# A change to a kernel

A Trainium2 kernel in raw Bass. Each change is traced through the code before it is run; then its result is given, and at the end why.

## The inputs

From the reference program:

~~~python
kernel_name = 'mk_flamingo_gated_d2_seqx_r8_daa9d4'
~~~

The reference program's inputs, by name, type and shape:

~~~text
x: float32 [16, 64, 256]
ctx_2048: float32 [16, 64, 256]
g_xattn: float32 [2]
g_ffn: float32 [2]
L0_xattn_ln_w: float32 [256]
L0_xattn_ln_b: float32 [256]
L0_xattn_wq: float32 [2048, 256]
L0_xattn_wq_scale: float32 []
L0_xattn_q_in_scale: float32 [256]
L0_xattn_wqx: float32 [2048, 256]
L0_xattn_wqx_scale: float32 []
L0_xattn_qx_in_scale: float32 [256]
L0_xattn_wk: float32 [1024, 256]
L0_xattn_wk_scale: float32 []
L0_xattn_k_in_scale: float32 [256]
L0_xattn_wv: float32 [1024, 256]
L0_xattn_wv_scale: float32 []
L0_xattn_v_in_scale: float32 [256]
L0_xattn_w_kv_x: float32 [2048, 256]
L0_xattn_qln_w: float32 [128]
L0_xattn_qln_b: float32 [128]
L0_xattn_kln_w: float32 [128]
L0_xattn_kln_b: float32 [128]
L0_xattn_qxln_w: float32 [128]
L0_xattn_qxln_b: float32 [128]
L0_xattn_kxln_w: float32 [128]
L0_xattn_kxln_b: float32 [128]
L0_xattn_wproj: float32 [256, 4096]
L0_xattn_proj_w_scale: float32 []
L0_xattn_proj_in_scale: float32 []
L0_xattn_proj_smooth: float32 [4096]
L0_ffn_router_w: float32 [32, 256]
L0_ffn_w_gate: float32 [32, 256, 96]
L0_ffn_w_up: float32 [32, 256, 96]
L0_ffn_w_down: float32 [32, 96, 256]
L1_xattn_gamma: float32 []
L1_ffn_gate_W_packed: int32 [2048, 128]
L1_ffn_gate_scales: float32 [2048, 8]
L1_ffn_up_W_packed: int32 [2048, 128]
L1_ffn_up_scales: float32 [2048, 8]
L1_ffn_down_W_packed: int32 [256, 1024]
L1_ffn_down_scales: float32 [256, 64]
~~~

## The kernel

This version passes the check below. Parts that the changes do not touch are left out, as marked.

~~~python
from contextlib import ExitStack
import numpy as np
import concourse.bass as bass
from concourse import mybir
ALU = mybir.AluOpType
ACT = mybir.ActivationFunctionType
AX = mybir.AxisListType
F32 = mybir.dt.float32
F32R = mybir.dt.float32r
BF16 = mybir.dt.bfloat16
U16 = mybir.dt.uint16
FP8 = mybir.dt.float8e4
I32 = mybir.dt.int32
P = 128
BATCH, SEQ, HID = 16, 64, 256
TOKENS = BATCH * SEQ
TILES = TOKENS // P
CH = HID // P
HEADS, GROUPS, HD = 16, 8, 128
HPG = HEADS // GROUPS
EPS = 1e-5
# ... lines 22 to 26 left out
STEPS = 8
LOW_PIECE = 384
# ... lines 29 to 34 left out
def row_stats(nc, dve, x, stats, mv, stats_out, s0, ready=None, halves=(0, 1)):
    for f in halves:
        for n in range(4 * f, 4 * f + 4):
            if ready is not None:
                dve.wait_ge(*ready(n))
            nc.vector.bn_stats(stats[:, n, :], x[:, n, :]).then_inc(stats_out, 1)
        for n in range(4 * f, 4 * f + 4):
            dve.wait_ge(stats_out, s0 + 4 * f + n + 1)
            nc.vector.bn_aggr(mv[:, n, :], stats[:, n, :]).then_inc(stats_out, 1)
def row_rstd(nc, pool, mv, rstd, half_neg, stats_in, s0, chain, c0, halves=(0, 1), twice=False):
    for f in halves:
        cols = slice(4 * f, 4 * f + 4)
# ... lines 47 to 51 left out
def row_scale(nc, dve, x, h, mv, rstd, rstd_in, d0, done, halves=(0, 1)):
    for n in range(4 * halves[0], 4 * halves[-1] + 4):
        if n % 4 == 0:
            dve.wait_ge(rstd_in, d0 + 2 * (n // 4) + 2)
        nc.vector.tensor_scalar(h[:, n, :], x[:, n, :], mv[:, n, 0:1], rstd[:, n:n + 1],
                                ALU.subtract, ALU.mult).then_inc(done, 1)
# ... lines 58 to 63 left out
def gated_attention(nc, k, a):
    x, ident, vec, ps = k.x, k.ident, k.vec, k.ps
    with ExitStack() as st:
        sb = lambda name, shape, dt: st.enter_context(nc.sbuf_tensor(name, shape, dt))
        sem = lambda name: st.enter_context(nc.semaphore(name))
        ctx_in = sb("ctx_in", [P, CH, TOKENS], F32)
        h_rows = sb("h_rows", [P, TILES, HID], F32)
        stats = sb("stats", [P, TILES, 6], F32)
        mv = sb("mv", [P, TILES, 2], F32)
# ... lines 73 to 97 left out
        rstd = sb("rstd6", [P, 2, 6], F32)
# ... lines 99 to 116 left out
        PROJ, S_BANK, PT_BANK, CAT_BANK = 0, 4, 5, 6
# ... lines 118 to 124 left out
        LAST_BANKS = (4, 5, 2, 3)
# ... lines 126 to 154 left out
        def _(pe):
            mm = nc.tensor.matmul
            def project(h, i):
                n, par = 4 * h + i, h // 2 % 2
                first, tokens = PROJ + 2 * (i % 2), slice((4 * (h % 2) + i) * P, (4 * (h % 2) + i) * P + P)
# ... lines 160 to 179 left out
            def turn_tile(h, i):
                n, bank = 4 * h + i, PROJ + 2 * (i % 2)
# ... lines 182 to 305 left out
        def _(act):
# ... lines 307 to 318 left out
            def squares(h, i):
# ... lines 320 to 324 left out
                for j in range(6):
                    bank = PROJ + 2 * (i % 2) + j // 4
# ... lines 327 to 344 left out
            def take(u, r):
                if u > 0:
                    act.wait_ge(s["catq_ready"], 2 * (u - 1) + r + 1)
                for j in range(2):
                    act.wait_ge(s["pv_ready"], 4 * u + 2 * r + j + 1)
                    dst = y16[:, r].rearrange("p h (q b s) -> p b q h s", q=4, b=2)[:, j]
# ... lines 351 to 489 left out
        def _(dve):
# ... lines 491 to 508 left out
            def centre_weights(g, c):
                dve.wait_ge(s["wt_summed"], CH * g + c + 1)
                rows = w_in[:, c, 0:CENTRED * P].rearrange("p (b d) -> p b d", b=CENTRED)
                nc.vector.scalar_tensor_tensor(rows, w_mean[:, c, :].unsqueeze(2).broadcast_to([P, CENTRED, HD]), -1.0 / HD, rows,
                                               ALU.mult, ALU.add).then_inc(s["wt_centred"], 1)
            def weights_low(g, c):
                dve.wait_ge(s["wt_hi_done"], CH * g + c + 1)
                for cols, kind in W_BLOCKS[g % 2]:
                    low, high = wt_lo[:, g % 2, c, cols], wt_hi[:, g % 2, c, cols].bitcast(F32)
# ... lines 518 to 523 left out
            def output_weights_low(g):
                dve.wait_ge(s["wp_hi_done"], g + 1)
                nc.vector.tensor_tensor(wp_lo[:].rearrange("p f o -> p (f o)"), wp_in[:].rearrange("p f o -> p (f o)"),
                                        wp_hi[:].rearrange("p f o -> p (f o)").bitcast(F32), ALU.subtract).then_inc(s["wp_lo_done"], 1)
            def normalise(h, i):
                n, bank = 4 * h + i, PROJ + 2 * (i % 2)
# ... lines 530 to 536 left out
            def queries(h, i):
                t, kind = 4 * (h % 2) + i, h // 2 % 2
                dve.wait_ge(s["tq_ready"], 4 * h + i + 1)
                nc.vector.tensor_scalar(qT[:, 2 * t:2 * t + 2].rearrange("p b h s -> p h b s"),
                                        ps[:, PROJ + 2 * (i % 2), :].rearrange("p (h b s) -> p h b s", h=2 * HPG, b=2),
                                        vec[:, V_HLN + 2 * kind:V_HLN + 2 * kind + 1],
                                        vec[:, V_HLN + 2 * kind + 1:V_HLN + 2 * kind + 2], ALU.mult, ALU.add).then_inc(s["tq_copied"], 1)
            def shift(u, r):
# ... lines 545 to 550 left out
                nc.vector.tensor_tensor(probs[:, r], scores, mx[:, r, :].unsqueeze(2).broadcast_to([P, 8, SEQ]),
                                        ALU.subtract).then_inc(s["shifted"], 1)
            def totals(u, r):
                dve.wait_ge(s["exp_done"], 2 * u + r + 1)
                nc.vector.tensor_reduce(total[:, r, :], probs[:, r], AX.X, ALU.add).then_inc(s["total_done"], 1)
# ... lines 556 to 570 left out
            def add_outputs(u, j):
# ... lines 572 to 574 left out
                nc.vector.tensor_tensor(rows, rows, ps[:, out_bank(u) + j, :], ALU.add).then_inc(s["out_added"], 1)
            def add_to_rows(first, count):
                rows = x[:, first:first + count, :].rearrange("p t o -> p (t o)")
                nc.vector.scalar_tensor_tensor(rows, acc[:, first:first + count, :].rearrange("p t o -> p (t o)"), out_scale[:, 0:1],
                                               rows, ALU.mult, ALU.add).then_inc(s["acc_scaled"], 1)
            def tail():
                half = TILES // 2
                totals(LAST - 1, 1)
                nc.vector.tensor_scalar(out_scale[:], vec[:, S_PW:S_PW + 1], vec[:, S_PI:S_PI + 1], k.gain[:, 0:1],
                                        ALU.mult, ALU.mult).then_inc(s["fin_step"], 1)
# ... lines 585 to 658 left out
            for t in range(4):
                nc.vector.tensor_scalar(w_scale[:, CH * t:CH * t + CH], vec[:, V_IN + CH * t:V_IN + CH * t + CH],
                                        vec[:, S_WQ + t:S_WQ + t + 1], None, ALU.mult).then_inc(s["params_ready"], 1)
# ... lines 662 to 673 left out
class TurnedNorm:
    def __init__(self, nc, k, st, name, interleaved):
        sb = lambda n, shape, dt: st.enter_context(nc.sbuf_tensor(name + n, shape, dt))
        sem = lambda n: st.enter_context(nc.semaphore(name + n))
        self.nc, self.k, self.interleaved = nc, k, interleaved
        self.h = sb("h", [P, TILES, HID], F32)
        self.stats = sb("stats", [P, TILES, 6], F32)
        self.mv = sb("mv", [P, TILES, 2], F32)
        self.rstd = sb("rstd", [P, TILES], F32)
        self.stats_done, self.rstd_step, self.normed, self.turned, self.high, self.low = [
            sem(n) for n in ("stats_done", "rstd_step", "row_normed", "rows_turned", "h_high", "h_low")]
    def vector_stats(self, dve, halves=(0, 1)):
        row_stats(self.nc, dve, self.k.x, self.stats, self.mv, self.stats_done, 0, halves=halves)
    def gpsimd(self, pool, halves=(0, 1)):
        row_rstd(self.nc, pool, self.mv, self.rstd, self.k.half_neg, self.stats_done, 0, self.rstd_step, 0, halves)
    def vector_rows(self, dve, halves=(0, 1)):
        row_scale(self.nc, dve, self.k.x, self.h, self.mv, self.rstd, self.rstd_step, 0, self.normed, halves)
    def vector_low(self, dve):
        nc, k = self.nc, self.k
        for j in range(2 * CH):
            half, c = divmod(j, CH)
            cols = slice(half * 512, half * 512 + 512)
            dve.wait_ge(self.high, j + 1)
            nc.vector.tensor_tensor(k.hT_lo[:, c, cols], k.ps[:, j, :], k.hT_hi[:, c, cols].bitcast(F32), ALU.subtract
                                    ).then_inc(self.low, 1)
    def tensor(self, pe):
        nc, k = self.nc, self.k
        for j in range(2 * CH):
# ... lines 702 to 709 left out
            last.then_inc(self.turned, 1)
    def scalar(self, act):
        nc, k = self.nc, self.k
        for j in range(2 * CH):
            half, c = divmod(j, CH)
            act.wait_ge(self.turned, j + 1)
            nc.scalar.copy(k.hT_hi[:, c, half * 512:half * 512 + 512], k.ps[:, j, :]).then_inc(self.high, 1)
C_HEADS, C_DIM, C_PARTS = 8, 8, 4
C_ROWS = C_DIM * C_PARTS
C_GROUP = P // C_ROWS
class Context:
    def __init__(self, nc, k, a, st):
        sb = lambda n, shape, dt: st.enter_context(nc.sbuf_tensor("context_" + n, shape, dt))
        self.nc, self.k, self.a = nc, k, a
        self.rows = sb("rows", [P, TILES, HID], F32)
        self.split = sb("split", [P, BATCH, HID], F32R)
        self.turned = sb("turned", [P, CH, TOKENS], F32)
# ... lines 727 to 732 left out
        self.gain = sb("gain", [P, 1], F32)
        self.gain_ready = st.enter_context(nc.semaphore("context_gain_ready"))
        self.values_scaled = st.enter_context(nc.semaphore("context_values_scaled"))
        self.rows_in, self.spread_arrived, self.minus_arrived, self.turned_in, self.high, self.zeroed = [
            st.enter_context(nc.semaphore("context_" + n))
            for n in ("rows_in", "spread_arrived", "minus_arrived", "turned_in", "high", "zeroed")]
    def sync(self, sp):
# ... lines 740 to 743 left out
        sp.dma_start(self.turned[:], a["ctxT"]).then_inc(self.turned_in, 16)
# ... lines 745 to 752 left out
    def vector(self, dve, par):
        dve.wait_ge(self.high, par + 1)
        split_low(self.nc, self.split, self.rows, 0, TILES, None, (par,))
    def vector_gain(self, dve):
        k = self.k
        self.nc.vector.tensor_scalar(self.gain[:], k.vec[:, S_GAMMA:S_GAMMA + 1], k.gain[:, 1:2], None, ALU.mult).then_inc(self.gain_ready, 1)
    def scalar_values(self, act):
# ... lines 760 to 762 left out
        self.nc.scalar.activation(flat, flat, ACT.Copy, scale=self.gain[:, 0:1]).then_inc(self.values_scaled, 1)
# ... lines 764 to 768 left out
        for par in range(2):
# ... lines 770 to 772 left out
def split_high(copy, split, rows, first, last, done, pars=(0, 1)):
    for par in pars:
        dst = split[0:64].rearrange("p (n b) f -> p n b f", b=2)[:, first:last, par]
        copy(dst, rows[64 * par:64 * par + 64, first:last]).then_inc(done, 1)
def split_low(nc, split, rows, first, last, done, pars=(0, 1)):
    for par in pars:
        pairs = split[:].rearrange("p (n b) f -> p n b f", b=2)[:, first:last, par]
        low = nc.vector.tensor_tensor(pairs[64:128], rows[64 * par:64 * par + 64, first:last], pairs[0:64].bitcast(F32), ALU.subtract)
        if done is not None:
            low.then_inc(done, 1)
class Router:
    def __init__(self, nc, k, a, st):
        sb = lambda n, shape, dt: st.enter_context(nc.sbuf_tensor("route_" + n, shape, dt))
        self.nc, self.k, self.a = nc, k, a
        E = EXPERTS
# ... lines 788 to 798 left out
        self.merge_in, self.merged, self.by_expert_ready, self.rows_stored = [
            st.enter_context(nc.semaphore("route_" + n)) for n in ("merge_in", "merged", "by_expert_ready", "rows_stored")]
# ... lines 801 to 812 left out
    def tensor_merge(self, pe):
        E = EXPERTS
# ... lines 815 to 819 left out
    def scalar_by_expert(self, act):
        act.wait_ge(self.merged, 1)
        self.nc.scalar.copy(self.by_expert[:], self.k.ps[0:2 * EXPERTS, 3, :]).then_inc(self.by_expert_ready, 1)
    def tensor_logits(self, pe):
# ... lines 824 to 826 left out
        for j, (c, left) in enumerate(steps):
            for q in range(P // E):
                tiles = left[:, c, :].bitcast(F32).rearrange("p (t q n) -> p q t n", t=2, q=P // E)[:, q]
# ... lines 830 to 843 left out
    def scalar_quarters(self, act):
        act.wait_ge(self.quarters_ready, 1)
        self.nc.scalar.copy(self.quarters[:], self.k.ps[:, 3, 0:HID]).then_inc(self.quarters_copied, 1)
    def scalar_exponent(self, act):
        act.wait_ge(self.shifted, 1)
        self.nc.scalar.activation(self.probs[:], self.probs[:], ACT.Exp).then_inc(self.exp_done, 1)
    def scalar_copy(self, act):
        act.wait_ge(self.rw_turned, 1)
        self.nc.scalar.copy(self.k.rwT[:], self.k.ps[0:3 * EXPERTS, 2, :].bitcast(BF16)).then_inc(self.rw_copied, 1)
    def vector_ident(self, dve):
        nc = self.nc
        nc.vector.tensor_copy(self.ident16[:], self.k.ident[:]).then_inc(self.parts_ready, 1)
    def vector_choose(self, dve):
# ... lines 857 to 866 left out
        nc.vector.tensor_tensor(probs[:], logits, over(col[:]), ALU.subtract).then_inc(self.shifted, 1)
# ... lines 868 to 889 left out
class FourBitWeights:
    WALL = 6 * 2 * P
    def __init__(self, nc, k, a, st):
        sb = lambda n, shape, dt: st.enter_context(nc.sbuf_tensor("ffn_" + n, shape, dt))
# ... lines 894 to 939 left out
        self.turn.vector_stats(dve, halves=(0,))
    def vector_ahead(self, dve, x_done):
        nc, turn, half = self.nc, self.turn, TILES // 2
        turn.vector_rows(dve, halves=(0,))
        dve.wait_ge(x_done, TILES - 1)
        for n in range(half, TILES - 1):
            nc.vector.bn_stats(turn.stats[:, n, :], turn.k.x[:, n, :]).then_inc(turn.stats_done, 1)
        for n in range(half, TILES - 1):
            dve.wait_ge(turn.stats_done, 2 * half + n - half + 1)
            nc.vector.bn_aggr(turn.mv[:, n, :], turn.stats[:, n, :]).then_inc(turn.stats_done, 1)
    def vector_last_stats(self, dve):
        nc, turn, n = self.nc, self.turn, TILES - 1
        nc.vector.bn_stats(turn.stats[:, n, :], turn.k.x[:, n, :]).then_inc(turn.stats_done, 1)
        dve.wait_ge(turn.stats_done, 2 * TILES - 1)
        nc.vector.bn_aggr(turn.mv[:, n, :], turn.stats[:, n, :]).then_inc(turn.stats_done, 1)
    def scalar_ahead(self, act):
        act.wait_ge(self.s["w_ready"], 2)
        act.wait_ge(self.s["w_hi_done"], 1)
        self.nc.scalar.copy(self.w_hi[:, 1, :], self.w_all[:, 1, :]).then_inc(self.s["w_hi_done"], 1)
    def gpsimd_high(self, pool, pieces):
        if 0 in pieces:
            pool.wait_ge(self.s["w_ready"], 1)
        for n in pieces:
            cols = slice(n * LOW_PIECE, n * LOW_PIECE + LOW_PIECE)
# ... lines 964 to 966 left out
    def gpsimd_low(self, pool, pieces):
        pool.wait_ge(self.s["w_hi_done"], 1)
        for n in pieces:
            cols = slice(n * LOW_PIECE, n * LOW_PIECE + LOW_PIECE)
# ... lines 971 to 975 left out
        self.turn.gpsimd(pool, halves=(0,))
def gated_mlp(nc, k, a, name, moe, gain):
    NBLK = 3 if moe else 2
    STEPS = 8
    WG, WD = NBLK * P, NBLK * HID
    WALL = 2 * CH * WG + WD
    ps, x, ident = k.ps, k.x, k.ident
    func = ACT.Silu if moe else ACT.Gelu_apprx_tanh
    G_BANK, U_BANK, R_BANK, OUT = 0, 1, 2, 4
    with ExitStack() as st:
        sb = lambda n, shape, dt: st.enter_context(nc.sbuf_tensor(name + n, shape, dt))
        sem = lambda n: st.enter_context(nc.semaphore(name + n))
# ... lines 988 to 1000 left out
        outT = k.channel.outT if moe else sb("outT", [P, CH, TOKENS], F32)
        turn = TurnedNorm(nc, k, st, name, interleaved=False) if moe else k.ffn.turn
        router = Router(nc, k, a, st) if moe else None
        s = {n: sem(n) for n in ("pick_in", "shares_in0", "shares_in1", "shares_in2", "zeroed", "g_ready", "act_done", "u_ready",
                                 "gated", "r_ready", "inner_done", "in_hi_done", "in_lo_done", "d_done", "stored")}
        s.update(k.channel.ends if moe else {n: sem(n) for n in ("out_copied", "turned", "x_updated")})
        s.update({n: sem(n) for n in ("w_in0", "w_in1", "w_hi_done", "w_lo_done")} if moe else k.ffn.s)
        block = st.enter_context(nc.Block())
        used = "gated" if moe else "inner_done"
        HALF = TILES // 2
# ... lines 1011 to 1025 left out
        def _(sp):
# ... lines 1027 to 1033 left out
            def load_shares(j, b, blk, free):
                n = NBLK * b + blk
                slot = share_slot(j, n)
                if free and slot < 2:
                    sp.wait_ge(s["inner_done"], 2 * NBLK * 2 * j + 2 * n - 2)
# ... lines 1039 to 1072 left out
            if not moe:
                out_rows = k.out.rearrange("b s d -> (b s) d").rearrange("(n p) d -> p n d", p=P)
                for q in range(TILES // 2):
                    sp.wait_ge(s["x_updated"], q + 1)
# ... lines 1077 to 1079 left out
        def _(pool):
            nc.gpsimd.memset(zero[:], 0.0).then_inc(s["zeroed"], 1)
            def low(j, b, free):
                pool.wait_ge(s["w_hi_done"], 2 * j + b + 1)
                for piece in range(0, WALL, LOW_PIECE):
                    cols = slice(piece, piece + LOW_PIECE)
# ... lines 1086 to 1101 left out
        def _(pe):
# ... lines 1103 to 1108 left out
            def half_block(j, b, p, first=False):
# ... lines 1110 to 1113 left out
                for sem_free, sem_ready, bank, base in (("act_done", "g_ready", G_BANK, 0), (used, "u_ready", U_BANK, CH * WG)):
# ... lines 1115 to 1132 left out
            def down(j, b, p):
# ... lines 1134 to 1140 left out
                last.then_inc(s["d_done"], 1)
            def turn_out(half):
                for o in range(CH):
                    pe.wait_ge(s["out_copied"], CH * half + o + 1)
                    for t in range(HALF * half, HALF * half + HALF):
                        last = nc.tensor.transpose(ps[:, turned_bank(t // 2), (t % 2) * HID + o * P:(t % 2) * HID + o * P + P],
                                                   outT[:, o, t * P:t * P + P], ident[:])
                        if o == CH - 1 and t % 2:
                            last.then_inc(s["turned"], 1)
# ... lines 1150 to 1172 left out
        def _(act):
            def high(j, b, free):
# ... lines 1175 to 1178 left out
                if free:
                    act.wait_ge(s["d_done"], 2 * NBLK * (2 * j + b - 1))
                nc.scalar.copy(w_hi[:, b, :], w_all[:, b, :]).then_inc(s["w_hi_done"], 1)
# ... lines 1182 to 1187 left out
            def inner_high(j, b, p, first):
                v = at(j, b, p)
                act.wait_ge(s["inner_done"], v + 1)
                if not first:
                    act.wait_ge(s["d_done"], v - 1)
                nc.scalar.copy(in_hi[:, p % 2, :], inner[:, p % 2, :]).then_inc(s["in_hi_done"], 1)
            def out_copy(half):
                act.wait_ge(s["d_done"], at(STEPS // 2 - 1, 1, NBLK * (half + 1)))
                for o in range(CH):
                    nc.scalar.copy(outT[:, o, half * 512:half * 512 + 512], ps[:, OUT + 2 * o + half, :]).then_inc(s["out_copied"], 1)
            def steps(j, first):
                for b in range(2):
                    for blk in range(NBLK):
                        for half in range(2):
# ... lines 1202 to 1220 left out
                            if n == 2 * NBLK + 1 and not (isinstance(j, int) and j == STEPS // 2 - 1):
                                high(j + 1, 0, True)
            if moe:
                turn.scalar(act)
                high(0, 0, False)
                router.scalar_quarters(act)
                router.scalar_exponent(act)
            else:
                turn.scalar(act)
            steps(0, True)
            with act.Fori(1, STEPS // 2 - 1) as j:
                steps(j, False)
# ... lines 1233 to 1240 stand in the diff
                dve.wait_ge(s["turned"], q + 1)
                rows = x[:, 2 * q:2 * q + 2, :].rearrange("p t o -> p (t o)")
                nc.vector.scalar_tensor_tensor(rows, ps[:, turned_bank(q), :], k.gain[:, gain:gain + 1], rows, ALU.mult, ALU.add
                                               ).then_inc(s["x_updated"], 1)
            def unit(j, b, p, first):
                v, (blk, half) = at(j, b, p), blocks(j, b)[p]
                last_step = isinstance(j, int) and (j, b) == (STEPS // 2 - 1, 1)
                dve.wait_ge(s["act_done"], v + 1)
                dve.wait_ge(s["u_ready"], v + 1)
                if not first:
                    dve.wait_ge(s["in_lo_done"], v - 1)
                if moe:
                    nc.vector.tensor_tensor(act_g[:, p % 2, :], act_g[:, p % 2, :], ps[:, U_BANK, :], ALU.mult).then_inc(s["gated"], 1)
# ... lines 1254 to 1257 left out
                    else:
                        n = NBLK * b + blk
                        slot = share_slot(j, n)
                        dve.wait_ge(s[f"shares_in{slot}"], 32 if slot == 2 else 32 * (NBLK * j + n // 2 + 1 - (2 if slot == 0 else 1)))
                        share = shares[:, slot, half * 512:half * 512 + 512]
                    nc.vector.tensor_tensor(inner[:, p % 2, :], act_g[:, p % 2, :], share, ALU.mult).then_inc(s["inner_done"], 1)
                else:
                    nc.vector.tensor_tensor(inner[:, p % 2, :], act_g[:, p % 2, :], ps[:, U_BANK, :], ALU.mult).then_inc(s["inner_done"], 1)
# ... lines 1266 to 1272 stand in the diff
                if turns_first_half(j, b, p):
# ... lines 1274 to 1279 stand in the diff
                        for half in range(2):
                            n = (b * NBLK + blk) * 2 + half
                            unit(j, b, n - 2 * NBLK * b, first and n < 2)
                            if moe and first and n in (4, 8):
                                k.context.vector(dve, n // 4 - 1)
                            if not moe and not (isinstance(j, int) and j == STEPS // 2 - 1) and n % (2 * NBLK) > 0:
                                for step in range(2 * (n % (2 * NBLK)) - 2, 2 * (n % (2 * NBLK))):
                                    k.ffn.unpack(dve, j + 1, b, step, True)
            if moe:
# ... lines 1289 to 1291 left out
                turn.vector_rows(dve)
                turn.vector_low(dve)
                router.vector_choose(dve)
            else:
                k.ffn.vector_last_stats(dve)
                turn.vector_rows(dve, halves=(1,))
                turn.vector_low(dve)
            steps(0, True)
            with dve.Fori(1, STEPS // 2 - 1) as j:
# ... lines 1301 to 1307 stand in the diff
class ChannelRows:
    HALF = TILES // 2
    def __init__(self, nc, k, st):
        sb = lambda n, shape, dt: st.enter_context(nc.sbuf_tensor("rows_" + n, shape, dt))
        sem = lambda n: st.enter_context(nc.semaphore("rows_" + n))
        self.nc, self.k = nc, k
        self.outT = sb("outT", [P, CH, TOKENS], F32)
        self.h = sb("h", [P, TILES, HID], F32)
        self.stats = sb("stats", [P, TILES, 6], F32)
        self.mv = sb("mv", [P, TILES, 2], F32)
# ... lines 1318 to 1324 stand in the diff
            self.nc.vector.bn_stats(self.stats[:, n, :], self.k.x[:, n, :]).then_inc(self.s["stats_done"], 1)
    def vector_means(self, dve):
        for n in range(self.HALF):
            dve.wait_ge(self.s["stats_done"], n + 1)
# ... lines 1329 to 1363 stand in the diff
    k.channel = ChannelRows(nc, k, k.context_stack)
    with ExitStack() as st:
        sb = lambda n, shape, dt: st.enter_context(nc.sbuf_tensor("moe_" + n, shape, dt))
        k.hT_hi = sb("hT_hi", [P, CH, TOKENS], F32R)
        k.hT_lo = sb("hT_lo", [P, CH, TOKENS], F32R)
        k.rwT = sb("rwT", [3 * EXPERTS, TOKENS], BF16)
        gated_mlp(nc, k, a, "moe_", moe=True, gain=2)
def nvfp4_mlp(nc, k, a):
    with ExitStack() as st:
        sb = lambda n, shape, dt: st.enter_context(nc.sbuf_tensor("ffn_" + n, shape, dt))
        k.hT_hi = sb("hT_hi", [P, CH, TOKENS], F32R)
        k.hT_lo = sb("hT_lo", [P, CH, TOKENS], F32R)
        gated_mlp(nc, k, a, "ffn_", moe=False, gain=3)
    k.late_stack.close()
    k.context_stack.close()
def channel_attention(nc, k, a):
    x, ident, vec, ps = k.x, k.ident, k.vec, k.ps
    k.late_stack = ExitStack()
    k.ffn = FourBitWeights(nc, k, a, k.late_stack)
    with ExitStack() as st:
        sb = lambda name, shape, dt: st.enter_context(nc.sbuf_tensor("ca_" + name, shape, dt))
        sem = lambda name: st.enter_context(nc.semaphore("ca_" + name))
        h, split = k.channel.h, k.channel.split
        c_split, cT = k.context.split, k.context.turned
        spread, minus, mx, vmask = k.context.spread, k.context.minus, k.context.mx, k.context.vmask
        qk_rows = sb("qk_rows", [P, 3, 2, 2, HID], F32R)
        mT = sb("mT", [P, 2, HID], F32R)
        probs = sb("probs", [P, C_HEADS, 512], F32)
        turned = sb("turned", [P, 2, HID], F32)
# ... lines 1393 to 1409 stand in the diff
            b_use["rows", b, group] = len(b_use)
        for b in range(BATCH):
            for kind, what in (("rows", 0), ("head", 0), ("head", 1), ("head", 2), ("head", 3), ("head", 4), ("head", 5),
                               ("rows", 1), ("head", 6), ("head", 7)):
                if kind == "head":
                    b_use[kind, b, what] = len(b_use)
                elif b + 2 < BATCH:
                    b_use[kind, b + 2, what] = len(b_use)
        def cut(head):
            group, j = divmod(head, C_GROUP)
            return group, slice(C_ROWS * j, C_ROWS * j + C_ROWS)
        def scale_rows(engine, b, t):
            to, rows = slice(64 * (b % 2), 64 * (b % 2) + 64), slice(64 * t, 64 * t + 64)
            dst = weighed[to, :].rearrange("p (b r t d) -> p t b r d", r=2, t=2, d=C_DIM)[:, t]
            src = turned[rows, b % 2].rearrange("p (b h r d) -> p h b r d", h=2, r=2, d=C_DIM)[:, 0]
            return engine.tensor_tensor(dst, src, inv[rows, b % 2].unsqueeze(3).broadcast_to([64, HID // 32, 2, C_DIM]), ALU.mult)
# ... lines 1426 to 1430 left out
        def _(pe):
            mm = nc.tensor.matmul
            def replicate(b, group):
                n = b_use["rows", b, group]
                if n >= 3:
                    pe.wait_ge(s["b_taken"], n - 2)
                if 2 <= b < 2 * FIRST_TILES and group == 0:
# ... lines 1438 to 1443 stand in the diff
                last.then_inc(s["b_ready"], 1)
            def row_scores(b, pair):
                n = a_use(b, pair)
                if pair % 2 == 0:
                    pe.wait_ge(s["b_taken"], b_use["rows", b, pair // 2] + 1)
                if n >= 2:
                    pe.wait_ge(s["a_taken"], n - 1)
                for qt in range(CH):
                    for e in range(2):
                        group, rows = cut(2 * pair + e)
# ... lines 1454 to 1459 stand in the diff
                for qt in range(CH):
                    last = nc.tensor.transpose(ps[:, A_BANK + 2 * (n % 2), qt * P:qt * P + P], mx[:, qt, :], ident[:])
                last.then_inc(s["a_ready"], 1)
            def column_scores(b, pair):
                n = b_use["head", b, 2 * pair]
                if pair == 0:
                    pe.wait_ge(s["a_taken"], a_use(b, TURN) + 1)
                for e in range(2):
                    pe.wait_ge(s["b_taken"], n + e - 2)
                    group, rows = cut(2 * pair + e)
                    mm(ps[:, B_BANK + (n + e) % 3, :].rearrange("p (c n) -> p c n", c=CH), minus[rows, group, :],
                       mT[rows, b % 2, :].unsqueeze(1).broadcast_to([C_ROWS, CH, HID]), start=True, stop=False)
                for c in range(CH):
                    for e in range(2):
                        group, rows = cut(2 * pair + e)
                        last = mm(ps[:, B_BANK + (n + e) % 3, c * HID:c * HID + HID], qk_rows[rows, b % 3, group, 1, c * P:c * P + P],
                                  qk_rows[rows, b % 3, group, 0, :], start=False, stop=(c == CH - 1))
                        if c == CH - 1:
                            last.then_inc(s["b_ready"], 1)
            def spare(count):
                for _ in range(count):
                    mm(ps[:, OUT_BANK, HID:2 * HID], spread[:, 0, :], c_split[:, 0, :], start=False, stop=False, skip_group_check=True)
            def weigh(b, turn):
                pe.wait_ge(s["b_taken"], b_use["head", b, 4 * turn + 3] + 1)
                if turn == 0:
                    pe.wait_ge(s["values_set"], b + 1)
                    if b > 0:
                        pe.wait_ge(s["out_taken"], b)
                for c in range(CH):
                    for quarter in range(4):
                        t, e = divmod(quarter, 2)
                        last = mm(ps[32 * quarter:32 * quarter + 32, OUT_BANK, 0:HID], vmask[:, b % 2, c, 2 * turn + t + 4 * e, :],
                                  probs[:, 4 * turn + quarter, c * HID:c * HID + HID],
                                  start=(turn == 0 and c == 0), stop=(turn == 1 and c == CH - 1))
# ... lines 1494 to 1509 stand in the diff
                if b + 2 < BATCH:
                    replicate(b + 2, 0)
                if b + 1 < BATCH:
                    row_scores(b + 1, 1)
                column_scores(b, 0)
                if b > 0:
                    weigh(b - 1, 1)
                else:
                    spare(4)
                if b + 1 < BATCH:
                    row_scores(b + 1, 2)
# ... lines 1521 to 1528 stand in the diff
                if b + 2 < BATCH:
                    replicate(b + 2, 1)
                weigh(b, 0)
                if b == 0:
                    spare(6)
                column_scores(b, 3)
                if b + 1 < BATCH:
                    turn_maxima(b + 1)
                if b + 2 < BATCH:
                    row_scores(b + 2, 0)
            weigh(BATCH - 1, 1)
        @block.scalar
        def _(act):
            def take_rows(b, group):
                n = b_use["rows", b, group]
                act.wait_ge(s["b_ready"], n + 1)
                nc.scalar.copy(qk_rows[:, b % 3, group].rearrange("p w n -> p (w n)"), ps[:, B_BANK + n % 3, :]).then_inc(s["b_taken"], 1)
            def exponent(b, head):
                n = b_use["head", b, head]
                act.wait_ge(s["b_ready"], n + 1)
                if b > 0 and head % 4 == 0:
# ... lines 1550 to 1561 stand in the diff
                for head in range(6):
                    exponent(b, head)
                if b + 2 < BATCH:
                    take_rows(b + 2, 1)
                for head in range(6, C_HEADS):
                    exponent(b, head)
            k.ffn.scalar_ahead(act)
        @block.gpsimd
        def _(pool):
            def values(b):
                if b >= 2:
                    pool.wait_ge(s["pv_done"], 2 * (b - 1))
# ... lines 1574 to 1578 left out
                last.then_inc(s["values_set"], 1)
            def scale_values(b):
                pool.wait_ge(s["inverted"], b + 1)
                pool.wait_ge(s["values_set"], min(b + 3, BATCH))
                if b >= 2:
                    pool.wait_ge(s["turned_back"], b // 2)
                for t in range(2):
                    scale_rows(nc.gpsimd, b, t).then_inc(s["scaled"], 1)
                    pool.wait_ge(s["scaled"], 2 * b + t + 1)
            def add_values(i):
# ... lines 1589 to 1612 stand in the diff
                    k.ffn.gpsimd_low(pool, range(2 * (b - 11), 2 * (b - 11) + 2))
            add_values(TILES - 2)
            scale_values(BATCH - 2)
            k.ffn.gpsimd_ahead(pool)
        @block.vector
        def _(dve):
            def maxima(b, pair):
                n = a_use(b, pair)
                dve.wait_ge(s["a_ready"], n + 1)
                group, j = divmod(2 * pair, C_GROUP)
                dst = mx[:].rearrange("p q (j r) -> p j q r", j=C_GROUP)[:, j:j + 2, :, group]
# ... lines 1624 to 1629 stand in the diff
                nc.vector.tensor_copy(mT[:, b % 2], ps[:, A_BANK + 2 * (n % 2), 0:HID]).then_inc(s["a_taken"], 1)
            def turn_values(b):
                dve.wait_ge(s["pv_done"], 2 * (b + 1))
                if b >= 2:
                    dve.wait_ge(s["scaled"], 2 * (b - 1))
                nc.vector.transpose(turned[:, b % 2], ps[:, OUT_BANK, 0:HID]).then_inc(s["out_taken"], 1)
            def invert(b):
                dve.wait_ge(s["out_taken"], b + 1)
                nc.vector.reciprocal(inv[:, b % 2], turned[:, b % 2].rearrange("p (b r) -> p b r", r=32)[:, :, 2 * C_DIM:2 * C_DIM + 2]
                                     ).then_inc(s["inverted"], 1)
            def last_scale(b):
                dve.wait_ge(s["inverted"], b + 1)
                for t in range(2):
                    scale_rows(nc.vector, b, t).then_inc(s["scaled"], 1)
            def turn_back(i):
                dve.wait_ge(s["scaled"], 4 * i + 4)
                if i > 0:
                    dve.wait_ge(s["weighed"], i)
                nc.vector.transpose(part[:], weighed[:]).then_inc(s["turned_back"], 1)
# ... lines 1649 to 1663 stand in the diff
                if b + 1 < BATCH:
                    maxima(b + 1, 1)
                if b > 2 and b % 2 == 1:
# ... lines 1667 to 1672 stand in the diff
                    turn_values(b - 1)
                if b + 1 < BATCH:
# ... lines 1675 to 1684 stand in the diff
                if b + 2 < BATCH:
                    maxima(b + 2, 0)
            k.ffn.vector_ahead(dve, s["weighed"])
            turn_values(BATCH - 1)
            invert(BATCH - 1)
            last_scale(BATCH - 1)
            turn_back(TILES - 1)
# ... lines 1692 to 1696 left out
        sb = lambda name, shape, dt: ctx.enter_context(nc.sbuf_tensor(name, shape, dt))
        k.x = sb("x_rows", [P, TILES, HID], F32)
        k.ident = sb("ident", [P, P], F32)
        k.vec = sb("vec", [P, N_VEC], F32)
        k.gain = sb("gain", [P, 4], F32)
        k.eps = sb("eps", [P, 8], F32)
        k.half_neg = sb("half_neg", [P, 8], F32)
        k.ps = ctx.enter_context(nc.psum_tensor("ps", [P, 8, 512], F32))
# ... lines 1705 to 1718 left out
def lay_out(inputs):
# ... lines 1720 to 1729 left out
    head, product, channel = row // C_ROWS, row // C_DIM % C_PARTS, row % C_DIM
    spread = np.zeros((P, 2, 2, P), np.float32)
    for group in range(2):
# ... lines 1733 to 1737 left out
    for group in range(2):
# ... lines 1739 to 1745 left out
    rows = np.arange(EXPERTS * EXPERT_ROWS) // EXPERT_ROWS
# ... lines 1747 to 1767 left out
~~~

## The check

Each version is built for the chip and then run in the instruction-level simulator with its race detector on. The run must end, and the outputs must be finite and agree with the reference within bounds. A version can fail by a data race, a semaphore race, a deadlock, NaN or inf, wrong values, a read of memory that it has not written, or a refusal by the build. The simulator fills memory that was never written with NaN and refuses most reads of bytes that still belong to an earlier tile.

## Change 1, to the kernel above

~~~diff
--- before.py
+++ after.py
@@ -1233,8 +1233,11 @@
             steps(STEPS // 2 - 1, False)
             inner_high(STEPS // 2 - 1, 1, 2 * NBLK - 1, False)
             if moe:
-                k.channel.scalar_high(act, 0)
-            out_copy(1)
+                for t in range(2):
+                    k.channel.scalar_high(act, t)
+                act.wait_ge(s["d_done"], 2 * NBLK * STEPS)
+            else:
+                out_copy(1)
         @block.vector
         def _(dve):
             def update_rows(q):
@@ -1266,7 +1269,7 @@
                 if turns_first_half(j, b, p):
                     update_rows(0)
                 if moe and last_step and p == NBLK + 2:
-                    k.channel.vector_means(dve)
+                    k.channel.vector_scale(dve, (0, 1))
                 dve.wait_ge(s["in_hi_done"], v + 1)
                 nc.vector.tensor_tensor(in_lo[:, p % 2, :], inner[:, p % 2, :], in_hi[:, p % 2, :].bitcast(F32), ALU.subtract
                                         ).then_inc(s["in_lo_done"], 1)
@@ -1274,6 +1277,7 @@
                     update_rows(1)
                     if moe:
                         k.channel.vector_stats(dve)
+                        k.channel.vector_means(dve)
             def steps(j, first):
                 for b in range(2):
                     for blk in range(NBLK):
@@ -1301,7 +1305,8 @@
                 steps(j, False)
             steps(STEPS // 2 - 1, False)
             if moe:
-                k.channel.vector_rows(dve)
+                k.channel.vector_low(dve, 0)
+                k.channel.vector_scale(dve, (2, 3))
             else:
                 for q in range(HALF // 2, TILES // 2):
                     update_rows(q)
@@ -1318,7 +1323,7 @@
         self.rstd = sb("rstd", [P, TILES], F32)
         self.split = sb("split", [P, BATCH, HID], F32R)
         self.ends = {n: sem(n) for n in ("out_copied", "turned", "x_updated")}
-        self.s = {n: sem(n) for n in ("stats_done", "rstd_step", "row_normed", "h_high", "h_low")}
+        self.s = {n: sem(n) for n in ("stats_done", "rstd_step", "row_normed", "h_high", "h_low", "rest_high", "rest_low")}
     def vector_stats(self, dve):
         for n in range(self.HALF):
             dve.wait_ge(self.ends["x_updated"], n // 2 + 1)
@@ -1329,35 +1334,65 @@
             self.nc.vector.bn_aggr(self.mv[:, n, :], self.stats[:, n, :]).then_inc(self.s["stats_done"], 1)
     def gpsimd_rstd(self, pool, half):
         row_rstd(self.nc, pool, self.mv, self.rstd, self.k.half_neg, self.s["stats_done"], 0, self.s["rstd_step"], 0, (half,))
-    def vector_rows(self, dve):
-        row_scale(self.nc, dve, self.k.x, self.h, self.mv, self.rstd, self.s["rstd_step"], 0, self.s["row_normed"], (0,))
-        self.vector_low(dve, 0)
+    def vector_scale(self, dve, tiles):
+        dve.wait_ge(self.s["rstd_step"], 2)
+        for n in tiles:
+            self.nc.vector.tensor_scalar(self.h[:, n, :], self.k.x[:, n, :], self.mv[:, n, 0:1], self.rstd[:, n:n + 1],
+                                         ALU.subtract, ALU.mult).then_inc(self.s["row_normed"], 1)
     def scalar_high(self, act, t):
         act.wait_ge(self.s["row_normed"], t + 1)
         split_high(self.nc.scalar.copy, self.split, self.h, t, t + 1, self.s["h_high"])
     def vector_low(self, dve, t):
         dve.wait_ge(self.s["h_high"], 2 * t + 2)
         split_low(self.nc, self.split, self.h, t, t + 1, self.s["h_low"])
-    def vector_last_stats(self, dve):
-        row_stats(self.nc, dve, self.k.x, self.stats, self.mv, self.s["stats_done"], 0,
-                  ready=lambda n: (self.ends["x_updated"], n // 2 + 1), halves=(1,))
-    def vector_last_rows(self, dve):
-        row_scale(self.nc, dve, self.k.x, self.h, self.mv, self.rstd, self.s["rstd_step"], 0, self.s["row_normed"], (1,))
-    def tensor_last(self, pe, banks):
-        for q, bank in enumerate(banks):
-            for o in range(CH):
-                pe.wait_ge(self.ends["out_copied"], CH + o + 1)
-                for t in range(2):
-                    tile = self.HALF + 2 * q + t
-                    last = self.nc.tensor.transpose(self.k.ps[:, bank, t * HID + o * P:t * HID + o * P + P],
-                                                    self.outT[:, o, tile * P:tile * P + P], self.k.ident[:])
-            last.then_inc(self.ends["turned"], 1)
-    def vector_last_update(self, dve, banks):
-        for q, bank in enumerate(banks):
-            dve.wait_ge(self.ends["turned"], self.HALF // 2 + q + 1)
-            rows = self.k.x[:, self.HALF + 2 * q:self.HALF + 2 * q + 2, :].rearrange("p t o -> p (t o)")
-            self.nc.vector.scalar_tensor_tensor(rows, self.k.ps[:, bank, :], self.k.gain[:, 2:3], rows, ALU.mult, ALU.add
-                                                ).then_inc(self.ends["x_updated"], 1)
+    def scalar_last(self, act, o):
+        bank = 4 + 2 * o + 1
+        self.nc.scalar.copy(self.outT[:, o, 512:TOKENS], self.k.ps[:, bank, :]).then_inc(self.ends["out_copied"], 1)
+    def tensor_pair(self, pe, q, bank):
+        pe.wait_ge(self.ends["out_copied"], 2 * CH)
+        for o in range(CH):
+            for t in range(2):
+                tile = 2 * q + t
+                last = self.nc.tensor.transpose(self.k.ps[:, bank, t * HID + o * P:t * HID + o * P + P],
+                                                self.outT[:, o, tile * P:tile * P + P], self.k.ident[:])
+        return last
+    def vector_pair(self, q, bank):
+        rows = self.k.x[:, 2 * q:2 * q + 2, :].rearrange("p t o -> p (t o)")
+        return self.nc.vector.scalar_tensor_tensor(rows, self.k.ps[:, bank, :], self.k.gain[:, 2:3], rows, ALU.mult, ALU.add)
+    def pair_stats(self, dve, q):
+        before = 4 * q
+        for n in range(2):
+            self.nc.vector.bn_stats(self.stats[:, 2 * q + n, :], self.k.x[:, 2 * q + n, :]).then_inc(self.s["stats_done"], 1)
+        for n in range(2):
+            dve.wait_ge(self.s["stats_done"], before + n + 1)
+            self.nc.vector.bn_aggr(self.mv[:, 2 * q + n, :], self.stats[:, 2 * q + n, :]).then_inc(self.s["stats_done"], 1)
+    def pair_rstd(self, pool, q):
+        nc, cols, before = self.nc, slice(2 * q, 2 * q + 2), 2 * q - 2
+        pool.wait_ge(self.s["stats_done"], 4 * q + 4)
+        nc.gpsimd.tensor_scalar(self.rstd[:, cols], self.mv[:, cols, 1], 1.0, EPS, ALU.mult, ALU.add).then_inc(self.s["rstd_step"], 1)
+        pool.wait_ge(self.s["rstd_step"], before + 1)
+        nc.gpsimd.tensor_tensor(self.rstd[:, cols], self.rstd[:, cols], self.k.half_neg[:, cols], ALU.pow).then_inc(self.s["rstd_step"], 1)
+    def pair_scale(self, pool, q):
+        pool.wait_ge(self.s["rstd_step"], 2 * q)
+        for n in (2 * q, 2 * q + 1):
+            self.nc.gpsimd.tensor_scalar(self.h[:, n, :], self.k.x[:, n, :], self.mv[:, n, 0:1], self.rstd[:, n:n + 1],
+                                         ALU.subtract, ALU.mult).then_inc(self.s["row_normed"], 1)
+    def turned_pair(self, q, par):
+        return self.split[:].rearrange("p (n b) f -> p n b f", b=2)[:, 2 * q:2 * q + 2, par]
+    def pair_high(self, pool, q, before):
+        pool.wait_ge(self.s["row_normed"], 2 * q + 2)
+        for n, (par, to) in enumerate(((0, 0), (1, 0), (1, 64))):
+            pool.wait_ge(*(before if n == 0 else (self.s["rest_high"], 3 * q - 3 + n)))
+            self.nc.gpsimd.tensor_copy(self.turned_pair(q, par)[to:to + 64], self.h[64 * par:64 * par + 64, 2 * q:2 * q + 2]
+                                       ).then_inc(self.s["rest_high"], 1)
+        pool.wait_ge(self.s["rest_high"], 3 * q)
+    def pair_low(self, pool, q, before):
+        pool.wait_ge(*before)
+        for par in range(2):
+            high = self.turned_pair(q, par)[64 * par:64 * par + 64]
+            self.nc.gpsimd.tensor_tensor(self.turned_pair(q, par)[64:128], self.h[64 * par:64 * par + 64, 2 * q:2 * q + 2],
+                                         high.bitcast(F32), ALU.subtract).then_inc(self.s["rest_low"], 1)
+            pool.wait_ge(self.s["rest_low"], 2 * q - 1 + par)
 def mixture_of_experts(nc, k, a):
     k.context_stack = ExitStack()
     k.context = Context(nc, k, a, k.context_stack)
@@ -1393,17 +1428,18 @@
         inv = sb("inv", [P, 2, HID // 32, 2], F32)
         weighed = sb("weighed", [P, HID], F32)
         part = sb("part", [P, HID], F32)
-        s = {n: sem(n) for n in ("rest_high", "rest_low",
-                                 "a_ready", "a_taken", "b_ready", "b_taken", "pv_done", "values_set",
+        table = sb("table", [P, 1], F32)
+        s = {n: sem(n) for n in ("a_ready", "a_taken", "b_ready", "b_taken", "pv_done", "values_set",
                                  "out_taken", "inverted", "scaled", "turned_back", "weighed")}
         s.update(k.channel.s)
         A_BANK, B_BANK, OUT_BANK = 0, 4, 7
-        LAST_BANKS = (OUT_BANK, B_BANK + 2)
         PAIRS = C_HEADS // 2
         FIRST_TILES = 2
         block = st.enter_context(nc.Block())
         def a_use(b, what):
-            return (PAIRS + 1) * b + what
+            return (PAIRS + 1) * b + what + ((b, what) >= (1, 3)) + ((b, what) >= (2, 3))
+        def rows_use(q):
+            return a_use(q - 1, 2) + 1
         TURN = PAIRS
         b_use = {}
         for b, group in ((0, 0), (0, 1), (1, 0), (1, 1)):
@@ -1438,6 +1474,8 @@
                     pe.wait_ge(s["h_low"], b // 2 * 2 + 2)
                 elif b >= 2 * FIRST_TILES and group == 0 and b % 4 == 0:
                     pe.wait_ge(s["rest_low"], b // 2)
+                if (b, group) == (0, 1):
+                    pe.wait_ge(k.channel.ends["out_copied"], CH + 1)
                 for which, src in enumerate((split, c_split)):
                     last = mm(ps[:, B_BANK + n % 3, which * HID:which * HID + HID], spread[:, 2 * group + which, :], src[:, b, :],
                               start=True, stop=True)
@@ -1454,6 +1492,10 @@
                         last = mm(ps[:, A_BANK + 2 * (n % 2) + e, qt * HID:qt * HID + HID], qk_rows[rows, b % 3, group, 0, qt * P:qt * P + P],
                                   qk_rows[rows, b % 3, group, 1, :], start=True, stop=True)
                 last.then_inc(s["a_ready"], 1)
+            def turn_rows(q):
+                n = rows_use(q)
+                pe.wait_ge(s["a_taken"], n - 1)
+                k.channel.tensor_pair(pe, q, A_BANK + 2 * (n % 2)).then_inc(s["a_ready"], 1)
             def turn_maxima(b):
                 n = a_use(b, TURN)
                 pe.wait_ge(s["a_taken"], n)
@@ -1494,16 +1536,16 @@
                 last.then_inc(s["pv_done"], 1)
             pe.wait_ge(s["h_low"], 2)
             replicate(0, 0)
+            row_scores(0, 0)
+            row_scores(0, 1)
             replicate(0, 1)
-            k.channel.tensor_last(pe, LAST_BANKS)
-            row_scores(0, 0)
-            pe.wait_ge(k.channel.ends["x_updated"], TILES // 2)
             replicate(1, 0)
-            row_scores(0, 1)
+            row_scores(0, 2)
             replicate(1, 1)
-            for pair in range(2, PAIRS):
-                row_scores(0, pair)
-                spare(5)
+            pe.wait_ge(k.channel.ends["out_copied"], 2 * CH)
+            spare(4)
+            row_scores(0, 3)
+            spare(6)
             turn_maxima(0)
             row_scores(1, 0)
             for b in range(BATCH):
@@ -1521,8 +1563,8 @@
                 if b == 0:
                     spare(4)
                 column_scores(b, 1)
-                if b == 0:
-                    spare(4)
+                if b < 2:
+                    turn_rows(b + 2)
                 if b + 1 < BATCH:
                     row_scores(b + 1, 3)
                 column_scores(b, 2)
@@ -1550,12 +1592,13 @@
                     act.wait_ge(s["pv_done"], 2 * (b - 1) + head // 4 + 1)
                 nc.scalar.activation(probs[:, head, :], ps[:, B_BANK + n % 3, :], ACT.Exp, scale=float(C_DIM) ** -0.5
                                      ).then_inc(s["b_taken"], 1)
-            for b in range(2):
-                for group in range(2):
-                    take_rows(b, group)
-                    if (b, group) == (0, 0):
-                        for t in range(1, FIRST_TILES):
-                            k.channel.scalar_high(act, t)
+            take_rows(0, 0)
+            k.channel.scalar_last(act, 0)
+            take_rows(0, 1)
+            take_rows(1, 0)
+            k.channel.scalar_last(act, 1)
+            take_rows(1, 1)
+            nc.scalar.activation(table[:], k.eps[:, 0:1], ACT.Exp)
             for b in range(BATCH):
                 if b + 2 < BATCH:
                     take_rows(b + 2, 0)
@@ -1589,24 +1632,22 @@
                 pool.wait_ge(s["turned_back"], i + 1)
                 nc.gpsimd.tensor_tensor(x[:, i, :], x[:, i, :], part[:], ALU.add).then_inc(s["weighed"], 1)
                 pool.wait_ge(s["weighed"], i + 1)
-            def rest_high(first, last, n0):
-                pool.wait_ge(s["row_normed"], last)
-                for par in range(2):
-                    pool.wait_ge(*((s["values_set"], 2) if n0 + par == 0 else (s["rest_high"], n0 + par)))
-                    dst = split[0:64].rearrange("p (n b) f -> p n b f", b=2)[:, first:last, par]
-                    nc.gpsimd.tensor_copy(dst, h[64 * par:64 * par + 64, first:last]).then_inc(s["rest_high"], 1)
             pool.wait_ge(k.context.values_scaled, 1)
             values(0)
             values(1)
-            k.channel.gpsimd_rstd(pool, 1)
-            rest_high(FIRST_TILES, TILES // 2, 0)
-            rest_high(TILES // 2, TILES, 2)
-            pool.wait_ge(s["rest_high"], 4)
+            k.channel.pair_high(pool, 1, (s["values_set"], 2))
+            k.channel.pair_low(pool, 1, (s["rest_high"], 3))
             for b in range(2, BATCH):
                 values(b)
                 if b > 2 and b % 2 == 0:
                     add_values(b // 2 - 2)
                 scale_values(b - 2)
+                if b in (3, 5):
+                    k.channel.pair_rstd(pool, (b + 1) // 2)
+                    k.channel.pair_scale(pool, (b + 1) // 2)
+                    k.channel.pair_high(pool, (b + 1) // 2, (s["row_normed"], b + 3))
+                if b in (4, 6):
+                    k.channel.pair_low(pool, b // 2, (s["scaled"], 2 * (b - 2) + 2))
                 if 9 <= b <= 10:
                     k.ffn.gpsimd_high(pool, range(2 * (b - 9), 2 * (b - 9) + 2))
                 if 11 <= b <= 12:
@@ -1624,6 +1665,13 @@
                 bank = A_BANK + 2 * (n % 2)
                 nc.vector.tensor_reduce(dst, ps[:, bank:bank + 2, :].rearrange("p e (q l) -> p e q l", q=CH), AX.X, ALU.max
                                         ).then_inc(s["a_taken"], 1)
+            def update_rows(q):
+                n = rows_use(q)
+                dve.wait_ge(s["a_ready"], n + 1)
+                k.channel.vector_pair(q, A_BANK + 2 * (n % 2)).then_inc(s["a_taken"], 1)
+            def row_stats_of(q):
+                dve.wait_ge(s["a_taken"], rows_use(q) + 1)
+                k.channel.pair_stats(dve, q)
             def take_maxima(b):
                 n = a_use(b, TURN)
                 dve.wait_ge(s["a_ready"], n + 1)
@@ -1649,15 +1697,9 @@
             def last_add(i):
                 dve.wait_ge(s["turned_back"], i + 1)
                 nc.vector.tensor_tensor(x[:, i, :], x[:, i, :], part[:], ALU.add).then_inc(s["weighed"], 1)
-            k.channel.vector_last_update(dve, LAST_BANKS)
-            maxima(0, 0)
-            k.channel.vector_last_stats(dve)
-            maxima(0, 1)
-            for t in range(1, FIRST_TILES):
-                k.channel.vector_low(dve, t)
-            maxima(0, 2)
-            k.channel.vector_last_rows(dve)
-            maxima(0, 3)
+            k.channel.vector_low(dve, 1)
+            for pair in range(PAIRS):
+                maxima(0, pair)
             take_maxima(0)
             maxima(1, 0)
             for b in range(BATCH):
@@ -1667,6 +1709,8 @@
                     turn_back((b - 3) // 2)
                 if b + 1 < BATCH:
                     maxima(b + 1, 2)
+                if b < 2:
+                    update_rows(b + 2)
                 if b == BATCH - 1:
                     k.ffn.vector_stats_ahead(dve, s["weighed"])
                 if b > 0:
@@ -1675,10 +1719,9 @@
                     maxima(b + 1, 3)
                 if b > 0:
                     invert(b - 1)
-                if b < 3:
-                    dve.wait_ge(s["rest_high"], 2 if b == 0 else 4)
-                    split_low(nc, split, h, FIRST_TILES + 2 * b, FIRST_TILES + 2 * b + 2, s["rest_low"])
-                elif b < 15:
+                if 1 <= b < 3:
+                    row_stats_of(b + 1)
+                elif 3 <= b < 15:
                     k.ffn.unpack(dve, 0, (b - 3) // 6, (b - 3) % 6, False)
                 if b + 1 < BATCH:
                     take_maxima(b + 1)
~~~

### Trace

1. Hunks in order.
- MoE scalar tail: `scalar_high` for t=0,1 and a `d_done` wait replace `out_copy(1)`; banks 5 and 7 stay unread.
- MoE vector `unit`: `vector_means` moves next to `vector_stats`; `vector_scale(dve, (0, 1))` takes its place.
- MoE vector tail: `vector_low(0)`, then `vector_scale((2, 3))`.
- `ChannelRows`: `rest_high`/`rest_low` become its semaphores; new pair helpers touch outT, x, stats, mv, rstd, h and split.
- Channel attention: `table`, new `a_use` numbering, `rows_use`, and the `out_copied` wait in `replicate(0,1)`.
- PE: new prologue, and `turn_rows` in b=0,1. ACT: `scalar_last` and a table activation. Pool: the pair work. DVE: `update_rows` and `row_stats_of`.

2. MoE tail count. `act.wait_ge(s["d_done"], 2 * NBLK * STEPS)` is 2·3·8 = 48. The removed `out_copy(1)` waited for `at(3, 1, 6)`, the full seven earlier steps plus six halves: 6·7+6 = 48. The counts agree, so the sums in `OUT + 2*o + 1` (banks 5 and 7) are complete before ACT ends the block.

3. Stats count. `vector_stats` gives `stats_done` 1..4. `vector_means` waits for 1..4 and raises it to 8. Both are in DVE order after `update_rows(1)`. Could `vector_scale` at p=5 precede the stats? The old `vector_means` at that same point waited for bn_stats increments from this same queue, so the stats block lies earlier. `vector_scale` waits for `rstd_step` 2, which Pool's `gpsimd_rstd` half 0 supplies. Its call in the MoE Pool block is left out. The old `row_scale` also waited for 2, so the call exists, but its place in the queue cannot be seen. Pool work for the last step must be finished before PE runs that step, so no printed cycle appears.

4. The MoE handoff. DVE raises `row_normed` to 1 and 2. ACT after `inner_high` waits for 1 and 2 and raises `h_high` to 4. DVE then waits for `h_high` 2 in `vector_low(0)`, giving `h_low` 2. `vector_scale((2,3))` brings `row_normed` to 4. DVE's p=5 `in_hi` wait is served by the `inner_high` placed before `scalar_high`, so ACT and DVE do not hold each other.

5. Banks at the start of channel attention. B uses 0,1,2,3 are banks 4,5,6,4. Bank 4 and bank 6 were copied by `out_copy(0)` (o=0,1; half 0). Does `replicate(0,1)` overwrite bank 5 too soon? It waits for `out_copied` CH+1 = 3, raised by `scalar_last(0)` reading bank 4+0+1 = 5. ACT order is `take_rows(0,0)`, `scalar_last(0)`, `take_rows(0,1)`, so ACT does not need the blocked replicate first. Bank 7 is first written by `spare(4)`, after `out_copied` 4, which is `scalar_last(1)`. `row_scores(0,2)` needs `b_taken` 2; `replicate(1,1)` needs 1. ACT reaches both. There is no bank conflict here.
`spare` uses `start=False` on columns 256..511, left with old sums. `turn_values` reads only `0:HID`, so that content is never consumed.

6. `a_use` numbering. (0,0..4) = 0..4; (1,0..2) = 5,6,7; `rows_use(2)` = 8; (1,3) = 9; (1,4) = 10; (2,0..2) = 11,12,13; `rows_use(3)` = 14; (2,3) = 15; (2,4) = 16; (3,0) = 17. PE at b=0 issues `row_scores(1,2)`, `turn_rows(2)`, `row_scores(1,3)`: 7,8,9. DVE issues `maxima(1,2)`, `update_rows(2)`, `maxima(1,3)`: the same order. Every number has one `a_ready` and one `a_taken`. A middle trip, b=5: (6,1) = 31+2 = 33, contiguous as before. The last, (15,4) = 79+2 = 81, closes the sequence.

7. Bank reuse for the turned rows. Use 8 writes bank 0 after `a_taken` 7, so use 6 (banks 0,1) is read out. Use 14 waits for 13, so use 12 is read out. Row scores 9 uses banks 2,3 and waits for `a_taken` 8, covering use 7. `tensor_pair` fills all 512 columns: t·256 + o·128. Its source, outT columns 512..1023, is written by `scalar_last`, and `out_copied` 4 covers both o. outT belongs to `k.context_stack`, closed only after the ffn.

8. Can `update_rows` block DVE in a circle? At b=1 DVE waits for `a_ready` 15 before `turn_values(0)`. PE issues `turn_rows(3)` after `column_scores(1,1)` and before `weigh(1,0)`, which is what waits for `out_taken` 1. Before it, `weigh(0,1)` has been issued and the ACT exponents of heads 0..3 need only `pv_done` 1. The path is acyclic. At b=0, `column_scores(0,0)` needs `a_taken` 5, given by the prologue's `take_maxima(0)`.

9. x, stats and rstd for tiles 4..7. `row_stats_of(2)` at b=1 waits for `a_taken` 9 and `row_stats_of(3)` at b=2 for 15, so `vector_pair` has finished, as the Trainium skill's VectorE page requires for a same-engine read-after-write. q=2: bn_stats raise 8 to 10, waits 9 and 10, bn_aggr to 12. q=3: to 14, waits 13 and 14, then 16. Pool waits for 12 and 16. `rstd_step`: 2→3, wait 3, →4, wait 4; then 5, 6. `half_neg` has 8 columns. `pair_scale` on GpSimd reads only SBUF; the Trainium skill does not say that pointer scalars are barred there. `add_values(4)` on x comes at b=12, behind the DVE chain.

10. `row_normed` now has two producers. Pool waits for 4 in `pair_high(1)` before its own increments 5..8, so DVE's four cannot mix with them. Waits 6 and 8 are Pool's.

11. Split on Pool. `rest_high`: q=1 waits 1,2, end 3; q=2 waits 4,5, end 6; q=3 waits 7,8, end 9. Is the third copy, (1,64), overwritten wrongly? `pair_low(par=1)` reads it at [64:128] against h[64:128] and writes the difference in place: the same result as `split_low`. par=0 reads both inputs at [0:64] and writes [64:128]. The GPSIMD page warns that consecutive Pool instructions are no barrier between Q7 cores; the explicit `rest_high` waits cover the shifted reads, and `rest_low` is waited for at 1..6. All outputs are F32R, as the matmul reads them. The waits `(scaled, 6)` and `(scaled, 10)` at b=4,6 match `scale_values(2)` and `(4)`.

12. PE readers. `replicate(4,0)` needs `rest_low` 2, from `pair_low(1)` before Pool's loop. `replicate(8,0)`, issued at b=6, needs 4 from Pool b=4, which needs `pv_done` 6 from PE b=3. `replicate(12,0)` at b=10 needs 6 from Pool b=6, needing `pv_done` 10 from PE b=5. `replicate(2,0)` needs `h_low` 4 from `vector_low(1)`, first on DVE, with `h_high` already 4. No wait points forward.

13. Leftovers. The removed `x_updated` wait on PE guarded the old uses of banks 7 and 6 for turning, which are gone. `table` is [P,1], never read; it reads `k.eps`, an outer tensor whose initialisation is left out. `stats_ahead` and `unpack` keep their ranges. `half` 0 and `turned` 2 in MoE have no later waiter for more.

14. Weighing. Every printed count closes. The riskiest new access is PE writing bank 5 while it holds the MoE sums; `pe.wait_ge(k.channel.ends["out_copied"], CH + 1)` closes it. The next risk is the Pool split across cores, closed by the `rest_high` waits. Unseen remain the fill of `k.eps` and the place of `gpsimd_rstd`. The forecast is a pass.

Verdict before the run: it passes the check (chance of passing: 83 in 100).

### Result

The version passed the check. It also gave the right result on a Trainium2 chip.

## Why change 1 passed

A near version failed with a data race:

~~~text
RaceCondition: Serialization hazard (Pool instruction with Q7 core 4 reading SBUF partitions 64-79 then Pool instruction with Q7 core 0 reading SBUF partitions 64-79): the earlier instruction is Pool instruction #265 and engine Pool is only synchronized with Pool instructions through #249 when the current instruction issues; two Q7 cores both reading, or both writing, the same 16 SBUF partitions at the same time can corrupt data and hang the Pool engine (seen on trn2 hardware). Make the Pool engine wait for the earlier instruction's completion before it issues the current one.
Earlier instruction:
[cut]
~~~

From that version to this one:

~~~diff
--- before.py
+++ after.py
@@ -1380,15 +1380,18 @@
     def turned_pair(self, q, par):
         return self.split[:].rearrange("p (n b) f -> p n b f", b=2)[:, 2 * q:2 * q + 2, par]
-    def pair_high(self, pool, q):
+    def pair_high(self, pool, q, before):
         pool.wait_ge(self.s["row_normed"], 2 * q + 2)
-        for par, to in ((0, 0), (1, 0), (1, 64)):
+        for n, (par, to) in enumerate(((0, 0), (1, 0), (1, 64))):
+            pool.wait_ge(*(before if n == 0 else (self.s["rest_high"], 3 * q - 3 + n)))
             self.nc.gpsimd.tensor_copy(self.turned_pair(q, par)[to:to + 64], self.h[64 * par:64 * par + 64, 2 * q:2 * q + 2]
                                        ).then_inc(self.s["rest_high"], 1)
-    def pair_low(self, pool, q):
         pool.wait_ge(self.s["rest_high"], 3 * q)
+    def pair_low(self, pool, q, before):
+        pool.wait_ge(*before)
         for par in range(2):
             high = self.turned_pair(q, par)[64 * par:64 * par + 64]
             self.nc.gpsimd.tensor_tensor(self.turned_pair(q, par)[64:128], self.h[64 * par:64 * par + 64, 2 * q:2 * q + 2],
                                          high.bitcast(F32), ALU.subtract).then_inc(self.s["rest_low"], 1)
+            pool.wait_ge(self.s["rest_low"], 2 * q - 1 + par)
 def mixture_of_experts(nc, k, a):
     k.context_stack = ExitStack()
@@ -1633,6 +1636,6 @@
             values(0)
             values(1)
-            k.channel.pair_high(pool, 1)
-            k.channel.pair_low(pool, 1)
+            k.channel.pair_high(pool, 1, (s["values_set"], 2))
+            k.channel.pair_low(pool, 1, (s["rest_high"], 3))
             for b in range(2, BATCH):
                 values(b)
@@ -1643,7 +1646,7 @@
                     k.channel.pair_rstd(pool, (b + 1) // 2)
                     k.channel.pair_scale(pool, (b + 1) // 2)
-                    k.channel.pair_high(pool, (b + 1) // 2)
+                    k.channel.pair_high(pool, (b + 1) // 2, (s["row_normed"], b + 3))
                 if b in (4, 6):
-                    k.channel.pair_low(pool, b // 2)
+                    k.channel.pair_low(pool, b // 2, (s["scaled"], 2 * (b - 2) + 2))
                 if 9 <= b <= 10:
                     k.ffn.gpsimd_high(pool, range(2 * (b - 9), 2 * (b - 9) + 2))
~~~

The version could most easily have broken in Pool's split of `h`, where neighbouring instructions start at different partitions. The message supplies the deciding rule: two Q7 cores both reading, or both writing, the same 16 partitions at once can corrupt data and hang Pool. Cores are counted from the operand's start. A read starting at 0 gives partitions 64-79 to core 4; a read of `h[64:128]` gives them to core 0.

The near version's `pair_high` issued its three copies with no wait between them. For pair 1 it also had no wait on the Pool work just before (for pairs 2 and 3 the wait for `row_normed` 2q+2 already covered `pair_scale`), and `pair_low` had no wait after each subtraction. Its run stopped on a core 4 read followed by a core 0 read of 64-79. Pool was synchronised only through #249 while the earlier instruction was #265. The message does not name the lines. The earlier instruction must read 64-79 from a start at partition 0, which the copy of `h[0:64]` does not do; it is likely one in `values`, whose body is left out.

This version waits on `before` ahead of the first copy: `(s["values_set"], 2)` or `(s["row_normed"], b + 3)`. It waits on `rest_high` 3q-2 and 3q-1 between copies and 3q after them. Ahead of `pair_low` it waits on `rest_high` 3 or on `scaled` 6 and 10, and then on `rest_low` after each subtraction. Each shifted access thus follows a completed neighbour. The chip run was also right.

The trace in hindsight. The forecast was right. Step 11 decided it: it recounted the waits (`rest_high` 1 to 9, `rest_low` 1 to 6, `scaled` 6 and 10), all correct. Its reason was narrower than the real one. It credited the waits with covering "the shifted reads" under the stale-data warning, and did not consider two cores reading or writing the same 16 partitions. That is why, for pair 1, the waits ahead of the first shifted read must also cover the neighbour in front. Steps 3 and 13 rested on left-out lines, the place of `gpsimd_rstd` and the fill of `k.eps`; the pass settles both for the simulator, and the correct chip run agrees. Step 14 ranked bank 5 first, although the near version failed on Pool.

To carry over. When Pool instructions with different start partitions are added, map each operand's 16-partition blocks to cores from its own start.
